# A change to a kernel

A Trainium2 kernel in raw Bass. Each change is traced through the code before it is run; then its result is given, and at the end why.

## The inputs

From the reference program:

~~~python
kernel_name = 'mk_flamingo_gated_d1_seqx_r8_e16fd3'
~~~

The reference program's inputs, by name, type and shape:

~~~text
x: float32 [32, 64, 128]
ctx_1024: float32 [32, 64, 128]
g_xattn: float32 [1]
g_ffn: float32 [1]
L0_xattn_w_q: float32 [128, 128]
L0_xattn_w_k: float32 [128, 128]
L0_xattn_w_v: float32 [128, 128]
L0_xattn_w_o: float32 [128, 128]
L0_ffn_Wr: float32 [128, 8]
L0_ffn_Wg: float32 [8, 128, 64]
L0_ffn_Wu: float32 [8, 128, 64]
L0_ffn_Wd: float32 [8, 64, 128]
L0_ffn_Sg: float32 [128, 128]
L0_ffn_Su: float32 [128, 128]
L0_ffn_Sd: float32 [128, 128]
L0_ffn_expert_bias: float32 [8]
~~~

## The kernel

This version passes the check below.

~~~python
from contextlib import ExitStack
import concourse.bass as bass
from concourse import mybir
F32 = mybir.dt.float32
F32R = mybir.dt.float32r
U32 = mybir.dt.uint32
ALU = mybir.AluOpType
ACT = mybir.ActivationFunctionType
AX = mybir.AxisListType
P = 128
SEQ = 64
SEQS = P // SEQ
HEADS, HD = 16, 8
PAIRS = HEADS // 2
QUADS = 4
SCALE = HD ** -0.5
EPS = 1e-5
EXPERTS, FE, FS = 8, 64, 128
F0 = 6 * FE
F1 = 2 * FE + FS
FALL = F0 + F1
CHUNKS = FALL // P
C_ID, C_MASK, C_IOTA, C_ONES, C_END = 0, 128, 132, 140, 204
A_Q, A_K, A_V, A_O, A_END = 0, 128, 256, 384, 512
E_G0, E_U0, E_R = 0, F0, 2 * F0
E_G1 = E_R + EXPERTS
E_U1 = E_G1 + F1
E_D = E_U1 + F1
E_END = E_D + CHUNKS * P
def block_kernel(nc, x, ctxT, gates, consts, w_attn, w_ffn, expert_bias, out):
    n_tiles = x.shape[0] // P
    x_tiles = x.rearrange("(t p) d -> p t d", p=P)
    out_tiles = out.rearrange("(t p) d -> t p d", p=P)
    last = n_tiles - 1
    with ExitStack() as stack:
        def sbuf(name, shape, dt=F32):
            return stack.enter_context(nc.sbuf_tensor(name, shape, dt))
        def sem(name):
            return stack.enter_context(nc.semaphore(name))
        cst = sbuf("cst", [P, C_END])
        wa = sbuf("wa", [P, A_END])
        we = sbuf("we", [P, E_END])
        we_hi = sbuf("we_hi", [P, E_D], F32R)
        we_lo = sbuf("we_lo", [P, E_D], F32R)
        bias = sbuf("bias", [P, EXPERTS])
        g_in = sbuf("g_in", [P, 2])
        g_tanh = sbuf("g_tanh", [P, 2])
        pows = sbuf("pows", [P, 3])
        ident = cst[:, C_ID:C_ID + P]
        head_mask = cst[:, C_MASK:C_MASK + 4]
        iota = cst[:, C_IOTA:C_IOTA + EXPERTS]
        x_all = sbuf("x_all", [P, n_tiles, P])
        ctx = sbuf("ctx", [P, 2, P])
        st1 = sbuf("st1", [P, 6])
        mv1 = sbuf("mv1", [P, 2])
        ve1 = sbuf("ve1", [P, 1])
        rstd1 = sbuf("rstd1", [P, 1])
        xln = sbuf("xln", [P, 2, P])
        xlnT = sbuf("xlnT", [P, P])
        qT = sbuf("qT", [P, 2, P])
        kT = sbuf("kT", [P, P])
        km = sbuf("km", [P, 2, SEQS, 4, SEQ])
        vx = sbuf("vx", [P, 2, SEQS * QUADS, 2, 48])
        row_max = sbuf("row_max", [P, HEADS])
        probs = sbuf("probs", [P, 2, HEADS, SEQ])
        pT = sbuf("pT", [P, PAIRS, P])
        rden = sbuf("rden", [P, P])
        oT = sbuf("oT", [P, P])
        x1 = sbuf("x1", [P, 2, P])
        st2 = sbuf("st2", [P, 6])
        mv2 = sbuf("mv2", [P, 2])
        ve2 = sbuf("ve2", [P, 1])
        rstd2 = sbuf("rstd2", [P, 1])
        x2ln = sbuf("x2ln", [P, P])
        x2h = sbuf("x2h", [P, P], F32R)
        x2l = sbuf("x2l", [P, P], F32R)
        logits = sbuf("logits", [P, EXPERTS])
        top = sbuf("top", [P, 8])
        top_at = sbuf("top_at", [P, 8], U32)
        top_atf = sbuf("top_atf", [P, 8])
        e21 = sbuf("e21", [P, 1])
        den2 = sbuf("den2", [P, 1])
        half_p = sbuf("half_p", [P, 2])
        pick = sbuf("pick", [P, 2, EXPERTS])
        rw = sbuf("rw", [P, EXPERTS + FS // FE])
        th = sbuf("th", [P, FALL])
        sg = sbuf("sg", [P, FALL])
        hu = sbuf("hu", [P, FALL])
        hw = sbuf("hw", [P, FALL])
        hT = sbuf("hT", [P, CHUNKS, P])
        outb = sbuf("outb", [P, 2, P])
        def bank(name):
            return stack.enter_context(nc.psum_tensor(name, [P, 512], F32))
        ps_s = stack.enter_context(nc.psum_tensor("ps_s", [P, HEADS, SEQ], F32))
        ps_t = [bank("ps_t0"), bank("ps_t1")]
        ps_g, ps_u, ps_qkv, ps_o = bank("ps_g"), bank("ps_u"), bank("ps_qkv"), bank("ps_o")
        Q, K, V, XT = (ps_qkv[:, P * i:P * (i + 1)] for i in range(4))
        X2T = XT
        O, Y2, Y1, _ = (ps_o[:, P * i:P * (i + 1)] for i in range(4))
        D = ps_t[0][:, 0:P]
        consts_in, attn_in, x_in, x_rest_in = sem("consts_in"), sem("attn_in"), sem("x_in"), sem("x_rest_in")
        ffn_in, small_in = sem("ffn_in"), sem("small_in")
        ctx_in = [sem("ctx_in0"), sem("ctx_in1")]
        stored = [sem("stored0"), sem("stored1")]
        we_hi_ready, we_lo_ready = sem("we_hi_ready"), sem("we_lo_ready")
        pows_ready, vx_zeroed, rw_half, gates_ready = sem("pows_ready"), sem("vx_zeroed"), sem("rw_half"), sem("gates_ready")
        st1_done, mv1_ready, rstd1_ready, ve1_done, xln_ready = sem("st1_done"), sem("mv1_ready"), sem("rstd1_ready"), sem("ve1_done"), sem("xln_ready")
        xT_ready, xlnT_ready, qkv_ready = sem("xT_ready"), sem("xlnT_ready"), sem("qkv_ready")
        kT_ready, qT_ready, vx_ready, km_ready = sem("kT_ready"), sem("qT_ready"), sem("vx_ready"), sem("km_ready")
        s_half_done, scores_ready = sem("s_half_done"), sem("scores_ready")
        max_done = [sem("max_done0"), sem("max_done1")]
        shifted = [sem("shifted0"), sem("shifted1")]
        probs_ready = [sem("probs_ready0"), sem("probs_ready1")]
        pT_ready = [sem("pT_ready0"), sem("pT_ready1")]
        pT_copied = [sem("pT_copied0"), sem("pT_copied1")]
        den_ready, rden_done, pv_ready, oT_ready, y1_ready = sem("den_ready"), sem("rden_done"), sem("pv_ready"), sem("oT_ready"), sem("y1_ready")
        x1_done, st2_done, mv2_ready, ve2_done, rstd2_ready = sem("x1_done"), sem("st2_done"), sem("mv2_ready"), sem("ve2_done"), sem("rstd2_ready")
        x2ln_ready, x2T_ready, x2h_ready, x2l_ready = sem("x2ln_ready"), sem("x2T_ready"), sem("x2h_ready"), sem("x2l_ready")
        g_ready = [sem("g_ready0"), sem("g_ready1")]
        u_ready = [sem("u_ready0"), sem("u_ready1")]
        th_ready = [sem("th_ready0"), sem("th_ready1")]
        sg_done = [sem("sg_done0"), sem("sg_done1")]
        hu_ready = [sem("hu_ready0"), sem("hu_ready1")]
        hw_ready = [sem("hw_ready0"), sem("hw_ready1")]
        logits_done, top_done, top_ready, e21_ready = sem("logits_done"), sem("top_done"), sem("top_ready"), sem("e21_ready")
        den2_done, p1_done, p2_done = sem("den2_done"), sem("p1_done"), sem("p2_done")
        picked, rw_done = sem("picked"), sem("rw_done")
        hT_ready = [sem("hT_ready0"), sem("hT_ready1")]
        hT_copied = [sem("hT_copied0"), sem("hT_copied1")]
        y2_ready, out_ready = sem("y2_ready"), sem("out_ready")
        block = stack.enter_context(nc.Block())
        def wait(eng, semaphore, value):
            if isinstance(value, int) and value <= 0:
                return
            eng.wait_ge(semaphore, value)
        def wait_apart(eng, semaphore, value, settled):
            if not isinstance(value, int):
                eng.wait_ge(settled, 1)
            wait(eng, semaphore, value)
        def run_steps(eng, step):
            for s in range(-2, 2):
                step(s, s % 2, s)
            with eng.Fori(2, last - 2, 2) as s:
                step(s, 0, 2)
                step(s + 1, 1, 3)
            for s in range(last - 1, last + 3):
                step(s, s % 2, s)
        def exists(t):
            return 0 <= t <= last
        part = [slice(0, F0), slice(F0, FALL)]
        g_cols = [slice(E_G0, E_G0 + F0), slice(E_G1, E_G1 + F1)]
        u_cols = [slice(E_U0, E_U0 + F0 + EXPERTS), slice(E_U1, E_U1 + F1)]
        width = [F0, F1]
        def v_window(slot, b, pair):
            c = pair % 2
            return vx[:, slot, QUADS * b + pair // 2, :, :].rearrange("p c w -> p (c w)")[:, 32 * c:32 * c + 32]
        @block.sync
        def _(sp):
            sp.dma_start(x_all[:, 0:2, :], x_tiles[:, 0:2, :]).then_inc(x_in, 16)
            sp.dma_start(cst[:], consts).then_inc(consts_in, 16)
            sp.dma_start(wa[:], w_attn).then_inc(attn_in, 16)
            sp.dma_start(x_all[:, 2:, :], x_tiles[:, 2:, :]).then_inc(x_rest_in, 16)
            def step(s, slot, k):
                n, q = s + 1, s - 2
                if exists(k + 1):
                    if k + 1 >= 2:
                        wait(sp, qkv_ready, n - 1)
                    sp.dma_start(ctx[:, 1 - slot, :], ctxT[:, bass.ds(n * P, P)]).then_inc(ctx_in[1 - slot], 16)
                if exists(k - 2):
                    wait(sp, out_ready, q + 1)
                    sp.dma_start(out_tiles[bass.ds(q, 1), :, :].rearrange("o p d -> p (o d)"),
                                 outb[:, slot, :]).then_inc(stored[slot], 16)
            run_steps(sp, step)
            sp.wait_ge(stored[0], 16 * ((n_tiles + 1) // 2))
            sp.wait_ge(stored[1], 16 * (n_tiles // 2))
        @block.scalar
        def _(act):
            act.dma_start(g_in[:], gates.partition_broadcast(P)).then_inc(small_in, 16)
            act.dma_start(bias[:], expert_bias.partition_broadcast(P)).then_inc(small_in, 16)
            act.dma_start(we[:], w_ffn).then_inc(ffn_in, 16)
            act.wait_ge(small_in, 32)
            act.activation(g_tanh[:], g_in[:], ACT.Tanh).then_inc(gates_ready, 1)
            act.wait_ge(vx_zeroed, 1)
            def step(s, slot, k):
                m, n, a, p, q = s + 2, s + 1, s, s - 1, s - 2
                hT_parts = ((0, range(3)), (1, range(3, CHUNKS)))
                def copy_hT(f, chunks):
                    wait(act, hT_ready[f], q + 1)
                    act.copy(hT[:, chunks[0]:chunks[-1] + 1, :],
                             ps_t[f][:, 0:len(chunks) * P].rearrange("p (c t) -> p c t", t=P)).then_inc(hT_copied[f], 1)
                def exponentials(c):
                    wait(act, shifted[c], a + 1)
                    half = probs[:, slot, 8 * c:8 * c + 8, :]
                    act.activation(half, half, ACT.Exp, scale=SCALE).then_inc(probs_ready[c], 1)
                def copy_pT(c):
                    wait(act, pT_ready[c], a + 1)
                    act.copy(pT[:, 4 * c:4 * c + 4, :], ps_t[c][:].rearrange("p (c t) -> p c t", t=P)).then_inc(pT_copied[c], 1)
                if exists(k - 2):
                    copy_hT(*hT_parts[0])
                if exists(k + 1):
                    wait(act, qkv_ready, n + 1)
                    wait(act, km_ready, n)
                    act.copy(kT[:], K).then_inc(kT_ready, 1)
                    act.copy(qT[:, 1 - slot, :], Q).then_inc(qT_ready, 1)
                    for h2 in range(2):
                        rows = slice(SEQ * h2, SEQ * (h2 + 1))
                        v_copy = act.copy(vx[rows, 1 - slot, :, :, HD * h2:HD * (h2 + 1)],
                                          V[rows, :].rearrange("p (bg c d) -> p bg c d", c=2, d=HD))
                    v_copy.then_inc(vx_ready, 1)
                if exists(k - 2):
                    copy_hT(*hT_parts[1])
                if exists(k):
                    exponentials(0)
                if exists(k - 1):
                    wait(act, x2T_ready, p + 1)
                    act.copy(x2h[:], X2T).then_inc(x2h_ready, 1)
                if exists(k):
                    copy_pT(0)
                    exponentials(1)
                if exists(k - 1):
                    wait(act, g_ready[0], p + 1)
                    act.activation(th[:, part[0]], ps_g[:, 0:F0], ACT.Tanh, scale=0.5).then_inc(th_ready[0], 1)
                    wait(act, top_ready, p + 1)
                    act.activation(e21[:], top[:, 0:1], ACT.Exp, bias=top[:, 1:2], scale=-1.0).then_inc(e21_ready, 1)
                if exists(k):
                    copy_pT(1)
                if exists(k + 2):
                    wait(act, xT_ready, m + 1)
                    act.copy(xlnT[:], XT).then_inc(xlnT_ready, 1)
                if exists(k - 1):
                    wait(act, g_ready[1], p + 1)
                    act.activation(th[:, part[1]], ps_g[:, 0:F1], ACT.Tanh, scale=0.5).then_inc(th_ready[1], 1)
            run_steps(act, step)
        @block.gpsimd
        def _(pool):
            pool.memset(pows[:, 0:1], -0.5)
            pool.memset(pows[:, 2:3], EPS)
            pool.memset(pows[:, 1:2], -1.0).then_inc(pows_ready, 1)
            pool.memset(rw[:], 0.5).then_inc(rw_half, 1)
            pool.wait_ge(pows_ready, 1)
            pool.wait_ge(rw_half, 1)
            pool.wait_ge(consts_in, 16)
            def inverse_root(t, mv, ve, rstd, mv_ready, ve_done, rstd_ready):
                wait(pool, mv_ready, t + 1)
                pool.tensor_tensor(ve[:], mv[:, 1:2], pows[:, 2:3], ALU.add).then_inc(ve_done, 1)
                wait(pool, ve_done, t + 1)
                pool.tensor_tensor(rstd[:], ve[:], pows[:, 0:1], ALU.pow).then_inc(rstd_ready, 1)
            def step(s, slot, k):
                m, n, p, q = s + 2, s + 1, s - 1, s - 2
                def weigh(f, t):
                    wait(pool, hu_ready[f], t + 1)
                    e0, e1 = part[f].start // FE, part[f].stop // FE
                    pool.tensor_tensor(hw[:, part[f]].rearrange("p (e f) -> p e f", f=FE),
                                       hu[:, part[f]].rearrange("p (e f) -> p e f", f=FE),
                                       rw[:, e0:e1].rearrange("p (e o) -> p e o", o=1).broadcast_to([P, e1 - e0, FE]),
                                       ALU.mult).then_inc(hw_ready[f], 1)
                if exists(k - 2):
                    weigh(1, q)
                if exists(k - 1):
                    inverse_root(p, mv2, ve2, rstd2, mv2_ready, ve2_done, rstd2_ready)
                if exists(k + 1):
                    wait(pool, kT_ready, n + 1)
                    keys = kT[:].rearrange("p (b o k) -> p b o k", b=SEQS, o=1).broadcast_to([P, SEQS, 4, SEQ])
                    mask = head_mask.rearrange("p (o j u) -> p o j u", o=1, u=1).broadcast_to([P, SEQS, 4, SEQ])
                    pool.tensor_tensor(km[:, 1 - slot, :, :, :], keys, mask, ALU.mult).then_inc(km_ready, 1)
                if exists(k + 2):
                    inverse_root(m, mv1, ve1, rstd1, mv1_ready, ve1_done, rstd1_ready)
                if exists(k - 1):
                    wait_apart(pool, top_ready, p + 1, pows_ready)
                    pool.tensor_copy(top_atf[:], top_at[:])
                    wait_apart(pool, e21_ready, p + 1, pows_ready)
                    pool.tensor_scalar(den2[:], e21[:], 2.0, 2.0, ALU.mult, ALU.add).then_inc(den2_done, 1)
                    wait(pool, den2_done, p + 1)
                    pool.tensor_tensor(half_p[:, 0:1], den2[:], pows[:, 1:2], ALU.pow).then_inc(p1_done, 1)
                    wait(pool, p1_done, p + 1)
                    pool.tensor_tensor(half_p[:, 1:2], e21[:], half_p[:, 0:1], ALU.mult).then_inc(p2_done, 1)
                    wait_apart(pool, p2_done, p + 1, pows_ready)
                    for i in range(2):
                        pick_i = pool.tensor_scalar(pick[:, i, :], iota, top_atf[:, i:i + 1], half_p[:, i:i + 1],
                                                    ALU.is_equal, ALU.mult)
                    pick_i.then_inc(picked, 1)
                    wait(pool, picked, p + 1)
                    pool.tensor_tensor(rw[:, 0:EXPERTS], pick[:, 0, :], pick[:, 1, :], ALU.add).then_inc(rw_done, 1)
                    wait(pool, rw_done, p + 1)
                    weigh(0, p)
            run_steps(pool, step)
        @block.vector
        def _(dve):
            dve.memset(vx[:], 0.0).then_inc(vx_zeroed, 1)
            dve.wait_ge(x_in, 16)
            dve.wait_ge(gates_ready, 1)
            def gated_part(f, p):
                wait(dve, th_ready[f], p + 1)
                dve.scalar_tensor_tensor(sg[:, part[f]], th[:, part[f]], 1.0, ps_g[:, 0:width[f]], ALU.add, ALU.mult) \
                   .then_inc(sg_done[f], 1)
            def up_part(f, p):
                if f == 1:
                    wait(dve, u_ready[f], p + 1)
                wait(dve, sg_done[f], p + 1)
                dve.tensor_tensor(hu[:, part[f]], sg[:, part[f]], ps_u[:, 0:width[f]], ALU.mult).then_inc(hu_ready[f], 1)
            def step(s, slot, k):
                m, a, p, q = s + 2, s, s - 1, s - 2
                def halves(c):
                    return slice(8 * c, 8 * c + 8)
                def maximum(c):
                    dve.tensor_reduce(row_max[:, halves(c)], ps_s[:, halves(c), :], AX.X, ALU.max).then_inc(max_done[c], 1)
                def shift(c):
                    wait(dve, max_done[c], a + 1)
                    dve.tensor_tensor(probs[:, slot, halves(c), :], ps_s[:, halves(c), :],
                                      row_max[:, halves(c)].rearrange("p (h o) -> p h o", o=1).broadcast_to([P, 8, SEQ]),
                                      ALU.subtract).then_inc(shifted[c], 1)
                if exists(k - 1):
                    wait(dve, y1_ready, p + 1)
                    dve.scalar_tensor_tensor(x1[:, 1 - slot, :], Y1, g_tanh[:, 0:1],
                                             x_all[:, bass.ds(p, 1), :].rearrange("p o d -> p (o d)"),
                                             ALU.mult, ALU.add).then_inc(x1_done, 1)
                if exists(k + 2):
                    if k == 0:
                        dve.wait_ge(x_rest_in, 16)
                    x_m = x_all[:, bass.ds(m, 1), :].rearrange("p o d -> p (o d)")
                    dve.bn_stats(st1[:], x_m).then_inc(st1_done, 1)
                if exists(k - 2):
                    up_part(1, q)
                if exists(k - 1):
                    wait(dve, x1_done, p + 1)
                    dve.bn_stats(st2[:], x1[:, 1 - slot, :]).then_inc(st2_done, 1)
                if exists(k - 1):
                    wait_apart(dve, st2_done, p + 1, gates_ready)
                    dve.bn_aggr(mv2[:], st2[:]).then_inc(mv2_ready, 1)
                if exists(k + 2):
                    if not exists(k - 1):
                        dve.wait_ge(st1_done, k + 3)
                    dve.bn_aggr(mv1[:], st1[:]).then_inc(mv1_ready, 1)
                if exists(k):
                    wait(dve, scores_ready, a + 1)
                    maximum(0)
                if exists(k):
                    shift(0)
                if exists(k - 1):
                    wait(dve, rstd2_ready, p + 1)
                    dve.tensor_scalar(x2ln[:], x1[:, 1 - slot, :], mv2[:, 0:1], rstd2[:, 0:1], ALU.subtract, ALU.mult) \
                       .then_inc(x2ln_ready, 1)
                if exists(k):
                    maximum(1)
                if exists(k - 1):
                    wait(dve, x2h_ready, p + 1)
                    dve.tensor_tensor(x2l[:], X2T, x2h[:].bitcast(F32), ALU.subtract).then_inc(x2l_ready, 1)
                if exists(k):
                    shift(1)
                if exists(k - 2):
                    wait(dve, y2_ready, q + 1)
                    if k - 2 >= 2:
                        wait(dve, stored[slot], (q - (k % 2)) * 8)
                    dve.scalar_tensor_tensor(outb[:, slot, :], Y2, g_tanh[:, 1:2], x1[:, slot, :],
                                             ALU.mult, ALU.add).then_inc(out_ready, 1)
                if exists(k + 2):
                    wait(dve, rstd1_ready, m + 1)
                    dve.tensor_scalar(xln[:, slot, :], x_m, mv1[:, 0:1], rstd1[:, 0:1], ALU.subtract, ALU.mult) \
                       .then_inc(xln_ready, 1)
                if exists(k - 1):
                    if k == 1:
                        dve.wait_ge(small_in, 32)
                    wait(dve, u_ready[0], p + 1)
                    dve.tensor_tensor(logits[:], ps_u[:, F0:F0 + EXPERTS], bias[:], ALU.add).then_inc(logits_done, 1)
                    wait_apart(dve, logits_done, p + 1, gates_ready)
                    dve.max(top[:], logits[:]).then_inc(top_done, 1)
                    wait_apart(dve, top_done, p + 1, gates_ready)
                    dve.max_index(top_at[:], top[:], logits[:]).then_inc(top_ready, 1)
                    gated_part(0, p)
                    up_part(0, p)
                if exists(k):
                    wait(dve, den_ready, a + 1)
                    dve.reciprocal(rden[:], D).then_inc(rden_done, 1)
                    wait(dve, pv_ready, a + 1)
                    wait(dve, rden_done, a + 1)
                    dve.tensor_tensor(oT[:], O, rden[:], ALU.mult).then_inc(oT_ready, 1)
                if exists(k - 1):
                    gated_part(1, p)
                if k == -1:
                    dve.wait_ge(ffn_in, 16)
                    dve.tensor_copy(we_hi[:], we[:, 0:E_D]).then_inc(we_hi_ready, 1)
                    dve.wait_ge(we_hi_ready, 1)
                    dve.tensor_tensor(we_lo[:], we[:, 0:E_D], we_hi[:].bitcast(F32), ALU.subtract).then_inc(we_lo_ready, 1)
            run_steps(dve, step)
        @block.tensor
        def _(pe):
            def scores(a, slot, half):
                for b in range(SEQS):
                    for quad in (half, half + 2):
                        rows = slice(32 * quad, 32 * quad + 32)
                        cols = slice(SEQ * b, SEQ * (b + 1))
                        mm = pe.matmul(ps_s[cols, 4 * quad:4 * quad + 4, :], qT[rows, slot, cols], km[rows, slot, b, :, :],
                                       start=True, stop=True, tile_position=(32 * quad, SEQ * b))
                return mm
            def gate_up(f):
                products = [(ps_g, g_cols[f], g_ready[f]), (ps_u, u_cols[f], u_ready[f])]
                order = products[::-1] if f == 0 else products
                for ps, cols, ready in order:
                    out_cols = ps[:, 0:cols.stop - cols.start]
                    pe.matmul(out_cols, x2h[:], we_lo[:, cols], start=True, stop=False)
                    pe.matmul(out_cols, x2h[:], we_hi[:, cols], start=False, stop=False)
                    pe.matmul(out_cols, x2l[:], we_hi[:, cols], start=False, stop=True).then_inc(ready, 1)
            def step(s, slot, k):
                m, n, a, p, q = s + 2, s + 1, s, s - 1, s - 2
                hT_parts = ((0, range(3)), (1, range(3, CHUNKS)))
                def transposed_products(f, chunks):
                    wait(pe, hw_ready[f], q + 1)
                    for i, c in enumerate(chunks):
                        mm = pe.transpose(ps_t[f][:, P * i:P * (i + 1)], hw[:, P * c:P * (c + 1)], ident)
                    mm.then_inc(hT_ready[f], 1)
                def down(f, chunks):
                    wait(pe, hT_copied[f], q + 1)
                    for c in chunks:
                        mm = pe.matmul(Y2, hT[:, c, :], we[:, E_D + P * c:E_D + P * (c + 1)],
                                       start=(c == 0), stop=(c == CHUNKS - 1))
                    return mm
                def transposed_probs(c):
                    wait(pe, probs_ready[c], a + 1)
                    for i in range(4):
                        h = 8 * c + 2 * i
                        mm = pe.transpose(ps_t[c][:, P * i:P * (i + 1)],
                                          probs[:, slot, h:h + 2, :].rearrange("p h k -> p (h k)"), ident)
                    mm.then_inc(pT_ready[c], 1)
                if exists(k):
                    wait(pe, s_half_done, a + 1)
                    scores(a, slot, 1).then_inc(scores_ready, 1)
                if exists(k - 2):
                    transposed_products(*hT_parts[0])
                if exists(k + 1):
                    wait(pe, ctx_in[1 - slot], (n - ((k + 1) % 2)) * 8 + 16)
                    wait(pe, xlnT_ready, n + 1)
                    pe.matmul(K, wa[:, A_K:A_K + P], ctx[:, 1 - slot, :], start=True, stop=True)
                    pe.matmul(Q, wa[:, A_Q:A_Q + P], xlnT[:], start=True, stop=True)
                    for b in range(SEQS):
                        for h2 in range(2):
                            mm = pe.matmul(V[SEQ * h2:SEQ * (h2 + 1), SEQ * b:SEQ * (b + 1)],
                                           ctx[:, 1 - slot, SEQ * b:SEQ * (b + 1)],
                                           wa[:, A_V + SEQ * h2:A_V + SEQ * (h2 + 1)],
                                           start=True, stop=True, tile_position=(0, SEQ * h2))
                    mm.then_inc(qkv_ready, 1)
                if exists(k - 2):
                    transposed_products(*hT_parts[1])
                    if exists(k - 1):
                        wait(pe, x1_done, p + 1)
                    down(*hT_parts[0])
                if exists(k - 1):
                    if exists(k + 1):
                        wait(pe, vx_ready, n + 1)
                    wait(pe, x2ln_ready, p + 1)
                    pe.transpose(X2T, x2ln[:], ident).then_inc(x2T_ready, 1)
                if exists(k - 2):
                    down(*hT_parts[1]).then_inc(y2_ready, 1)
                if exists(k):
                    transposed_probs(0)
                if exists(k - 1):
                    if k == 1:
                        pe.wait_ge(we_lo_ready, 1)
                    wait(pe, x2l_ready, p + 1)
                    wait(pe, hu_ready[1], p)
                    gate_up(0)
                if exists(k):
                    transposed_probs(1)
                if exists(k + 1):
                    wait(pe, shifted[1], n)
                    wait(pe, km_ready, n + 1)
                    wait(pe, qT_ready, n + 1)
                    scores(n, 1 - slot, 0).then_inc(s_half_done, 1)
                if exists(k):
                    wait(pe, pT_copied[0], a + 1)
                    wait(pe, pT_copied[1], a + 1)
                    for c in range(2):
                        for quad in range(QUADS):
                            mm = pe.matmul(D[32 * quad:32 * quad + 32, :], cst[:, C_ONES + 32 * c:C_ONES + 32 * (c + 1)],
                                           pT[:, 2 * quad + c, :], start=(c == 0), stop=(c == 1), tile_position=(0, 32 * quad))
                    mm.then_inc(den_ready, 1)
                if exists(k):
                    if exists(k - 2):
                        wait(pe, out_ready, q + 1)
                    for b in range(SEQS):
                        cols = slice(SEQ * b, SEQ * (b + 1))
                        for c in range(2):
                            for quad in range(QUADS):
                                pair = 2 * quad + c
                                mm = pe.matmul(O[32 * quad:32 * quad + 32, cols], v_window(slot, b, pair), pT[:, pair, cols],
                                               start=(c == 0), stop=(c == 1), tile_position=(0, 32 * quad))
                    mm.then_inc(pv_ready, 1)
                if exists(k - 1):
                    wait(pe, hu_ready[0], p + 1)
                    gate_up(1)
                if exists(k):
                    wait(pe, oT_ready, a + 1)
                    pe.matmul(Y1, oT[:], wa[:, A_O:A_O + P], start=True, stop=True).then_inc(y1_ready, 1)
                if exists(k + 2):
                    if k == -2:
                        pe.wait_ge(consts_in, 16)
                        pe.wait_ge(attn_in, 16)
                    wait(pe, xln_ready, m + 1)
                    if exists(k + 1) and not exists(k - 1):
                        wait(pe, vx_ready, n + 1)
                    pe.transpose(XT, xln[:, slot, :], ident).then_inc(xT_ready, 1)
            run_steps(pe, step)
def kernel(x, ctx_1024, g_xattn, g_ffn, L0_xattn_w_q, L0_xattn_w_k, L0_xattn_w_v, L0_xattn_w_o, L0_ffn_Wr,
           L0_ffn_Wg, L0_ffn_Wu, L0_ffn_Wd, L0_ffn_Sg, L0_ffn_Su, L0_ffn_Sd, L0_ffn_expert_bias):
    import numpy as np
    import concourse.bacc as bacc
    from concourse.bass_utils import run_bass_kernel_spmd
    shape = x.shape
    rows = shape[0] * shape[1]
    consts = np.zeros((P, C_END), np.float32)
    r = np.arange(P)
    consts[r, C_ID + r] = 1
    consts[r, C_MASK + r % 32 // HD] = 1
    consts[:, C_IOTA:C_IOTA + EXPERTS] = np.arange(EXPERTS)
    for c in range(2):
        for d in range(HD):
            consts[r, C_ONES + 32 * c + 16 * c + HD * (r // SEQ) + d] = 1
    wv = np.asarray(L0_xattn_w_v).reshape(PAIRS, 2, HD, P).transpose(1, 0, 2, 3).reshape(P, P)
    w_attn = np.concatenate([np.asarray(L0_xattn_w_q).T, np.asarray(L0_xattn_w_k).T, wv.T, np.asarray(L0_xattn_w_o).T], axis=1)
    def features(w, shared):
        return np.concatenate([np.asarray(w).transpose(1, 0, 2).reshape(P, EXPERTS * FE), np.asarray(shared)], axis=1)
    wg, wu = features(L0_ffn_Wg, L0_ffn_Sg), features(L0_ffn_Wu, L0_ffn_Su)
    wd = np.concatenate([np.asarray(L0_ffn_Wd).reshape(EXPERTS * FE, P), np.asarray(L0_ffn_Sd)], axis=0)
    wd = wd.reshape(CHUNKS, P, P).transpose(1, 0, 2).reshape(P, CHUNKS * P)
    w_ffn = np.concatenate([wg[:, :F0], wu[:, :F0], np.asarray(L0_ffn_Wr), wg[:, F0:], wu[:, F0:], wd], axis=1)
    arrays = {
        "x": np.asarray(x).reshape(rows, P),
        "ctxT": np.asarray(ctx_1024).reshape(rows, P).T,
        "gates": np.concatenate([np.asarray(g_xattn), np.asarray(g_ffn)]),
        "consts": consts,
        "w_attn": w_attn,
        "w_ffn": w_ffn,
        "expert_bias": np.asarray(L0_ffn_expert_bias),
    }
    arrays = {k: np.ascontiguousarray(v) for k, v in arrays.items()}
    nc = bacc.Bacc("TRN2", target_bir_lowering=False, num_devices=1)
    args = [nc.dram_tensor(k, v.shape, mybir.dt.from_np(v.dtype), kind="ExternalInput").ap() for k, v in arrays.items()]
    out = nc.dram_tensor("out", (rows, P), F32, kind="ExternalOutput").ap()
    block_kernel(nc, *args, out)
    got = run_bass_kernel_spmd(nc, [arrays], core_ids=[0])
    return got.results[0]["out"].reshape(shape)
~~~

## The check

Each version is built for the chip and then run in the instruction-level simulator with its race detector on. The run must end, and the outputs must be finite and agree with the reference within bounds. A version can fail by a data race, a semaphore race, a deadlock, NaN or inf, wrong values, a read of memory that it has not written, or a refusal by the build. The simulator fills memory that was never written with NaN and refuses most reads of bytes that still belong to an earlier tile.

## Change 1, to the kernel above

~~~diff
--- before.py
+++ after.py
@@ -98,7 +98,8 @@
         X2T = XT
         O, Y2, Y1, _ = (ps_o[:, P * i:P * (i + 1)] for i in range(4))
         D = ps_t[0][:, 0:P]
-        consts_in, attn_in, x_in, x_rest_in = sem("consts_in"), sem("attn_in"), sem("x_in"), sem("x_rest_in")
+        consts_in, attn_in = sem("consts_in"), sem("attn_in")
+        x_in, x_next_in, x_rest_in = sem("x_in"), sem("x_next_in"), sem("x_rest_in")
         ffn_in, small_in = sem("ffn_in"), sem("small_in")
         ctx_in = [sem("ctx_in0"), sem("ctx_in1")]
         stored = [sem("stored0"), sem("stored1")]
@@ -157,14 +158,15 @@
         @block.sync
         def _(sp):
             sp.dma_start(x_all[:, 0:2, :], x_tiles[:, 0:2, :]).then_inc(x_in, 16)
-            sp.dma_start(cst[:], consts).then_inc(consts_in, 16)
             sp.dma_start(wa[:], w_attn).then_inc(attn_in, 16)
-            sp.dma_start(x_all[:, 2:, :], x_tiles[:, 2:, :]).then_inc(x_rest_in, 16)
+            for n in range(2):
+                sp.dma_start(ctx[:, n, :], ctxT[:, P * n:P * (n + 1)]).then_inc(ctx_in[n], 16)
+            sp.dma_start(x_all[:, 2:4, :], x_tiles[:, 2:4, :]).then_inc(x_next_in, 16)
+            sp.dma_start(x_all[:, 4:, :], x_tiles[:, 4:, :]).then_inc(x_rest_in, 16)
             def step(s, slot, k):
                 n, q = s + 1, s - 2
-                if exists(k + 1):
-                    if k + 1 >= 2:
-                        wait(sp, qkv_ready, n - 1)
+                if exists(k + 1) and k + 1 >= 2:
+                    wait(sp, qkv_ready, n - 1)
                     sp.dma_start(ctx[:, 1 - slot, :], ctxT[:, bass.ds(n * P, P)]).then_inc(ctx_in[1 - slot], 16)
                 if exists(k - 2):
                     wait(sp, out_ready, q + 1)
@@ -175,6 +177,7 @@
             sp.wait_ge(stored[1], 16 * (n_tiles // 2))
         @block.scalar
         def _(act):
+            act.dma_start(cst[:], consts).then_inc(consts_in, 16)
             act.dma_start(g_in[:], gates.partition_broadcast(P)).then_inc(small_in, 16)
             act.dma_start(bias[:], expert_bias.partition_broadcast(P)).then_inc(small_in, 16)
             act.dma_start(we[:], w_ffn).then_inc(ffn_in, 16)
@@ -224,12 +227,12 @@
                     act.activation(e21[:], top[:, 0:1], ACT.Exp, bias=top[:, 1:2], scale=-1.0).then_inc(e21_ready, 1)
                 if exists(k):
                     copy_pT(1)
+                if exists(k - 1):
+                    wait(act, g_ready[1], p + 1)
+                    act.activation(th[:, part[1]], ps_g[:, 0:F1], ACT.Tanh, scale=0.5).then_inc(th_ready[1], 1)
                 if exists(k + 2):
                     wait(act, xT_ready, m + 1)
                     act.copy(xlnT[:], XT).then_inc(xlnT_ready, 1)
-                if exists(k - 1):
-                    wait(act, g_ready[1], p + 1)
-                    act.activation(th[:, part[1]], ps_g[:, 0:F1], ACT.Tanh, scale=0.5).then_inc(th_ready[1], 1)
             run_steps(act, step)
         @block.gpsimd
         def _(pool):
@@ -258,12 +261,14 @@
                     weigh(1, q)
                 if exists(k - 1):
                     inverse_root(p, mv2, ve2, rstd2, mv2_ready, ve2_done, rstd2_ready)
+                if exists(k + 2) and not exists(k):
+                    inverse_root(m, mv1, ve1, rstd1, mv1_ready, ve1_done, rstd1_ready)
                 if exists(k + 1):
                     wait(pool, kT_ready, n + 1)
                     keys = kT[:].rearrange("p (b o k) -> p b o k", b=SEQS, o=1).broadcast_to([P, SEQS, 4, SEQ])
                     mask = head_mask.rearrange("p (o j u) -> p o j u", o=1, u=1).broadcast_to([P, SEQS, 4, SEQ])
                     pool.tensor_tensor(km[:, 1 - slot, :, :, :], keys, mask, ALU.mult).then_inc(km_ready, 1)
-                if exists(k + 2):
+                if exists(k + 2) and exists(k):
                     inverse_root(m, mv1, ve1, rstd1, mv1_ready, ve1_done, rstd1_ready)
                 if exists(k - 1):
                     wait_apart(pool, top_ready, p + 1, pows_ready)
@@ -316,14 +321,16 @@
                                              ALU.mult, ALU.add).then_inc(x1_done, 1)
                 if exists(k + 2):
                     if k == 0:
+                        dve.wait_ge(x_next_in, 16)
+                    elif k == 2:
                         dve.wait_ge(x_rest_in, 16)
                     x_m = x_all[:, bass.ds(m, 1), :].rearrange("p o d -> p (o d)")
                     dve.bn_stats(st1[:], x_m).then_inc(st1_done, 1)
-                if exists(k - 2):
-                    up_part(1, q)
                 if exists(k - 1):
                     wait(dve, x1_done, p + 1)
                     dve.bn_stats(st2[:], x1[:, 1 - slot, :]).then_inc(st2_done, 1)
+                if exists(k - 2):
+                    up_part(1, q)
                 if exists(k - 1):
                     wait_apart(dve, st2_done, p + 1, gates_ready)
                     dve.bn_aggr(mv2[:], st2[:]).then_inc(mv2_ready, 1)
@@ -428,16 +435,15 @@
                     transposed_products(*hT_parts[0])
                 if exists(k + 1):
                     wait(pe, ctx_in[1 - slot], (n - ((k + 1) % 2)) * 8 + 16)
-                    wait(pe, xlnT_ready, n + 1)
                     pe.matmul(K, wa[:, A_K:A_K + P], ctx[:, 1 - slot, :], start=True, stop=True)
-                    pe.matmul(Q, wa[:, A_Q:A_Q + P], xlnT[:], start=True, stop=True)
                     for b in range(SEQS):
                         for h2 in range(2):
-                            mm = pe.matmul(V[SEQ * h2:SEQ * (h2 + 1), SEQ * b:SEQ * (b + 1)],
+                            pe.matmul(V[SEQ * h2:SEQ * (h2 + 1), SEQ * b:SEQ * (b + 1)],
                                            ctx[:, 1 - slot, SEQ * b:SEQ * (b + 1)],
                                            wa[:, A_V + SEQ * h2:A_V + SEQ * (h2 + 1)],
                                            start=True, stop=True, tile_position=(0, SEQ * h2))
-                    mm.then_inc(qkv_ready, 1)
+                    wait(pe, xlnT_ready, n + 1)
+                    pe.matmul(Q, wa[:, A_Q:A_Q + P], xlnT[:], start=True, stop=True).then_inc(qkv_ready, 1)
                 if exists(k - 2):
                     transposed_products(*hT_parts[1])
                     if exists(k - 1):
@@ -487,9 +493,6 @@
                 if exists(k - 1):
                     wait(pe, hu_ready[0], p + 1)
                     gate_up(1)
-                if exists(k):
-                    wait(pe, oT_ready, a + 1)
-                    pe.matmul(Y1, oT[:], wa[:, A_O:A_O + P], start=True, stop=True).then_inc(y1_ready, 1)
                 if exists(k + 2):
                     if k == -2:
                         pe.wait_ge(consts_in, 16)
@@ -498,6 +501,9 @@
                     if exists(k + 1) and not exists(k - 1):
                         wait(pe, vx_ready, n + 1)
                     pe.transpose(XT, xln[:, slot, :], ident).then_inc(xT_ready, 1)
+                if exists(k):
+                    wait(pe, oT_ready, a + 1)
+                    pe.matmul(Y1, oT[:], wa[:, A_O:A_O + P], start=True, stop=True).then_inc(y1_ready, 1)
             run_steps(pe, step)
 def kernel(x, ctx_1024, g_xattn, g_ffn, L0_xattn_w_q, L0_xattn_w_k, L0_xattn_w_v, L0_xattn_w_o, L0_ffn_Wr,
            L0_ffn_Wg, L0_ffn_Wu, L0_ffn_Wd, L0_ffn_Sg, L0_ffn_Su, L0_ffn_Sd, L0_ffn_expert_bias):
~~~

### Trace

1. Hunks in order.
 - Semaphores: `x_next_in` is added.
 - SP: the `cst` load leaves this queue; two `ctx` loads (tiles 0 and 1) move ahead of `run_steps`; the rest of `x_all` is split into 2:4 and 4:.
 - SP step: the `ctx` load now runs only for `k + 1 >= 2`.
 - ACT: issues the `cst` load; `th[:, part[1]]` moves ahead of the `xlnT` copy from XT.
 - Pool: `inverse_root(m, ...)` moves ahead of the `kT_ready` wait for k = -2 and -1.
 - DVE: waits `x_next_in` at k=0 and `x_rest_in` at k=2; `up_part(1, q)` moves behind `bn_stats(st2)`.
 - PE: `wait(pe, xlnT_ready, n + 1)` moves from before K to between V and Q; Q now carries `qkv_ready`. Bank `ps_qkv` holds K, Q, V and XT/X2T.
 - PE: the Y1 matmul moves behind the XT transpose. Bank `ps_o`.

2. `x_all` arrivals. `bn_stats(st1)` reads tile m = s+2. Steps -2 and -1 read tiles 0 and 1 after `x_in` 16. Step 0 reads tile 2 after `dve.wait_ge(x_next_in, 16)`, and step 1 reads tile 3 behind it in the same program. In the loop k=2 first has s=2, m=4, behind `dve.wait_ge(x_rest_in, 16)`; later trips repeat a constant already met. One DMA feeds each semaphore. The later read of `x_all` for `x1` is also on DVE. Closed.

3. `ctx` preload. Old step -1 (slot 1) loaded n=0 into side 0, and old step 0 loaded n=1 into side 1; the new loop does the same with `ctx[:, n, :]` and `ctx_in[n]`. At k=1, n=2, SP waits `qkv_ready` 1 and refills side 0. Is tile 0 fully read by then? `qkv_ready` now rides on Q, issued after K and V; the Trainium skill's TensorE page states that matmuls start and complete in program order, so tile 0's `ctx` reads are over. PE's wait values `(n - ((k + 1) % 2)) * 8 + 16` give 16, 16, 32, 32 for n = 0..3, matching one DMA per side per two tiles. The second increment on side 0 is issued only after PE passed its wait for 16 and finished tile 0, so two DMAs never share the count. Closed.

4. `cst` on ACT's queue. Pool waits `consts_in` 16 before reading `head_mask` and `iota`; PE waits it at k=-2 before `ident`. The increment remains a single 16. `small_in` still reaches 32 from its own two loads. Closed by those waits.

5. ACT order. `th` part 1 waits `g_ready[1]`, raised in PE's `gate_up(1)`, which still precedes the XT transpose. Can ACT's later `xlnT` copy block `gate_up(1)`? It waits `hu_ready[0]`, from DVE's `up_part(0, p)`, which needs `th_ready[0]`, produced earlier in ACT's step. No cycle. `xlnT` is overwritten only after `xT_ready`, whose transpose follows the previous Q on PE. Closed.

6. Pool. At k=-2 and -1 the first new call runs, and the second runs for k>=0 under `exists(k + 2) and exists(k)`, so each m gets one call. It needs `mv1_ready`, which DVE gives at step -1 after `st1_done`, without any key mask. `rstd1` for the next tile cannot be overwritten early: `mv1_ready` for m+1 follows DVE's previous `xln` instruction. Closed.

7. DVE swap. `bn_aggr(mv1)` in a step with `exists(k - 1)` rests on the `st2_done` wait; `bn_stats(st2)` is still issued after `bn_stats(st1)`, and the wait remains ahead of both aggregations. `up_part(1, q)` waits `sg_done[1]` and `u_ready[1]`, which come from the previous step. PE's `wait(pe, hu_ready[1], p)` comes later in PE's step and depends on nothing behind it. Closed.

8. Y1 behind XT. XT waits `xln_ready` m+1; DVE writes `xln` in the same step before its `den_ready` wait, with only the previous step's `y1_ready` behind it. No cycle. Y1 writes `ps_o` after `oT_ready`, which follows DVE's read of O, and after the `out_ready` wait that covers Y2. Closed.

9. The moved `xlnT_ready` wait. Does K's new place still respect bank `ps_qkv`? Layout: `Q, K, V, XT = (ps_qkv[:, P * i:P * (i + 1)] ...)`, with `ps_qkv` a [P, 512] F32 tensor. That is 2048 bytes per partition, one whole bank; XT occupies columns 384–511 and K columns 128–255. The reader is ACT's `act.copy(xlnT[:], XT).then_inc(xlnT_ready, 1)`. Formerly every K, Q and V matmul stood behind that count.
 First trip: PE step -2 ends with `pe.transpose(XT, xln[:, slot, :], ident).then_inc(xT_ready, 1)` for m=0. Y1 is absent at k=-2. PE step -1 begins: no scores, no transposed products, then `wait(pe, ctx_in[1 - slot], ...)` for 16, then K into `ps_qkv`. The `ctx` tile 0 load is now issued third on SP, before any step, so it can be in while LayerNorm of tile 0 is still running. K can therefore start straight behind the transpose, exactly when `xT_ready` 1 releases ACT to read XT. V follows, writing the same bank. Only Q waits for `xlnT_ready` 1.

10. Could something else order them? `ctx_in[0]` has no link to ACT's copy. Middle trip, PE step s=4: XT for tile 5 was transposed at the end of step 3. Next come Y1 (waits DVE's `oT_ready`), `s_half_done` (PE's own), and `hw_ready[0]` for q=2. The last leads through Pool to `e21_ready`, which ACT raises ahead of its `xlnT` copy in step 3. The `ctx_in` refill depends on an older `qkv_ready`. `oT_ready` rests on `den_ready` and hence `pT_copied`, also ahead of the copy in ACT's program. No path runs from the XT copy to K or V. The last tile's K has the same gap.

11. Do disjoint columns excuse it? The Trainium skill's PSUM page says that a TensorE write and a ScalarE read on one bank and 32-partition quadrant collide even at different addresses, and prescribes guarding by bank × quadrant. K and the XT copy both cover all 128 partitions. The code elsewhere guards by bank: `wait(pe, vx_ready, n + 1)` before XT protects ACT's read of V, which shares no bytes with XT. The stated check counts a PSUM bank conflict as a data race. The suspicion stands.

12. Bytes themselves: K does not overwrite XT, so finite values could still be right; the fault is the unordered bank access, not a value. The earlier readers of K, Q and V are covered by `vx_ready` in the previous step, and X2T by `x2l_ready`; only the XT copy lost its guard.

13. Weighing: loads, counts and deadlock paths close. The single fault is K and V of tile n writing `ps_qkv` while ACT copies XT of tile n. It is first met at tile 0 in step -1 and recurs for every tile. The forecast is a data race by PSUM bank conflict.

Verdict before the run: it fails with a data race (chance of passing: 9 in 100).

### Result

The version failed with a data race.

~~~text
PsumBankConflict: PSUM bank conflict (core 0): Activation READ(ps_qkv) and the earlier PE WRITE(ps_qkv) both use PSUM bank 6, partitions 0-31, and nothing orders them: the earlier instruction is PE instruction #2 and engine Activation is only synchronized with PE instructions through #1.
Prior Instruction I-835 :  PE Matmult wait:S[ctx_in0]>=16 out=[dt.float32@ps_qkv_set+128:[[512, 128], [1, 128]]] in=[dt.float32@ctx_set:[[256, 128], [1, 128]], dt.float32@wa_set+128:[[512, 128], [1, 128]]] start_tensor_calc=True stop_tensor_calc=True tile_size=(128, 128) tile_position=(0, 0) 
Current Instruction I-121 : ACT TensorCopy wait:S[xT_ready]>=1 out=[dt.float32@xlnT_set:[[128, 128], [1, 128]]] in=[dt.float32@ps_qkv_set+384:[[512, 128], [1, 128]]]  update:S[xlnT_ready]++1
~~~

## Trying a fix

Step 9 already found this fault. PE instruction #2 is the K matmul, column offset 128 of `ps_qkv`, behind `ctx_in0` 16 only; ACT's copy reads XT at offset 384 after `xT_ready` 1, which covers PE through #1. A repair can put `xlnT_ready` ahead of K and V.

~~~diff
--- before.py
+++ after.py
@@ -436,4 +436,5 @@
                 if exists(k + 1):
                     wait(pe, ctx_in[1 - slot], (n - ((k + 1) % 2)) * 8 + 16)
+                    wait(pe, xlnT_ready, n + 1)
                     pe.matmul(K, wa[:, A_K:A_K + P], ctx[:, 1 - slot, :], start=True, stop=True)
                     for b in range(SEQS):
@@ -443,5 +444,4 @@
                                            wa[:, A_V + SEQ * h2:A_V + SEQ * (h2 + 1)],
                                            start=True, stop=True, tile_position=(0, SEQ * h2))
-                    wait(pe, xlnT_ready, n + 1)
                     pe.matmul(Q, wa[:, A_Q:A_Q + P], xlnT[:], start=True, stop=True).then_inc(qkv_ready, 1)
                 if exists(k - 2):
~~~

Every K, V and Q write of tile n now follows ACT's XT copy of that tile. The counts stay the same. ACT's copy waits for the transpose and `gate_up(1)`, both in PE's previous step, so no cycle arises. Q remains last and its `qkv_ready` covers K and V. The other moves of the change keep their guards when traced; what remains is a second fault hidden by this early stop. Chance of passing: 91 in 100.

The patched version passed the check.

The run confirms that the wait ahead of K orders the reported pair, and no second fault showed; the patched version was not run on a chip. The patch cures the fault without excess order, since K and V both write the bank that ACT reads. It gives up issuing K and V before `xlnT` is copied; Q stays last with `qkv_ready`. The change's other moves passed together and none was tested alone.

## Why change 1 failed

The rule comes from the Trainium skill's PSUM page: a TensorE write and a ScalarE read of one bank and 32-partition quadrant must be ordered, even at different columns. Before the change, the `xlnT_ready` wait stood ahead of every K, Q and V write. On a chip, accesses that overlap raise `PSUM_COLLISION`, status 1004, and the colliding reader mostly gets wrong data.

The trace in hindsight. Steps 9 to 11 decided it: the moved wait, no other path from ACT's copy to K, and the bank rule that disjoint columns do not excuse.

Step 11 says that the stated check counts a PSUM bank conflict as a data race. The section on the check does not say so; only the result does.

Step 8 is false in "with only the previous step's `y1_ready` behind it": ahead of `xln` in a middle step DVE also waits for `scores_ready`, `rstd2_ready`, `x2h_ready`, `y2_ready` and `rstd1_ready`, among others. Of these, `y1_ready` is the one the moved Y1 raises, and it belongs to the previous step, so the finding of no cycle stands.

Step 6 places `mv1_ready` at step -1; for m=0 DVE gives it at step -2, since m is s+2. Its point stands, because no key mask is needed for either.

The message shows neither V's gap nor the one at later tiles; both follow from the code, and the one moved wait closes them in the patched version.

To carry over. When a wait is moved below a matmul because that matmul does not read the awaited data, check whether the wait also kept the matmul's PSUM bank free of another engine's read or write, even of a neighbouring slice.
